# A change to a kernel

A Trainium2 kernel in raw Bass. Each change is traced through the code before it is run; then its result is given, and at the end why.

## The inputs

From the reference program:

~~~python
kernel_name = 'mk_xattn_ffn_d1_seqx_r8_4f8848'
~~~

The reference program's inputs, by name, type and shape:

~~~text
x: float32 [4, 256, 256]
ctx_1024: float32 [4, 256, 128]
L0_xattn_in_proj_w: float32 [256, 128]
L0_xattn_conv_w: float32 [256, 4]
L0_xattn_conv_b: float32 [256]
L0_xattn_x_proj_w: float32 [40, 256]
L0_xattn_dt_proj_w: float32 [256, 8]
L0_xattn_dt_proj_b: float32 [256]
L0_xattn_A_log: float32 [256, 16]
L0_xattn_D: float32 [256]
L0_ffn_sw1: float32 [2, 256, 176]
L0_ffn_sb1: float32 [2, 176]
L0_ffn_sw2: float32 [2, 176, 256]
L0_ffn_sb2: float32 [2, 256]
L0_ffn_rw1: float32 [32, 256, 176]
L0_ffn_rb1: float32 [32, 176]
L0_ffn_rw2: float32 [32, 176, 256]
L0_ffn_rb2: float32 [32, 256]
L0_ffn_router_w: float32 [256, 32]
L0_ffn_router_b: float32 [32]
~~~

## The kernel

This version passes the check below. Parts that the changes do not touch are left out, as marked.

~~~python
from contextlib import ExitStack
import concourse.bass as bass
from concourse import mybir
F32 = mybir.dt.float32
F32R = mybir.dt.float32r
BF16 = mybir.dt.bfloat16
ALU = mybir.AluOpType
ACT = mybir.ActivationFunctionType
AX = mybir.AxisListType
P = 128
B, L, DX = 4, 256, 256
DC_IN = 128
KD = DX // P
NS, DR, KC = 16, 8, 4
NR, NSH, HID, TOPK = 32, 2, 176, 6
NT_S = -(-NSH * HID // P)
NT_R = NR * HID // P
NT = NT_S + NT_R
PAIRS = [[0, 1], [2]] + [[t, t + 1] for t in range(NT_S, NT, 2)]
NP = len(PAIRS)
NPR = NT_R // 2
NC = NS // 2
GROW = 16
GEXP = P // GROW
NG = NR // GEXP
NPART = HID // GROW
NBC = 2 * NS
NXA = NBC + DR
EPS = 1e-5
LOWEST = -3.0e38
HUGE = 3.0e38
WCH = 4
NW = -(-NT // WCH)
WRING = 4
BRING = 4
PAR = {}
_at = 0
for _name, _n in (("win", DX), ("cw", KD * KC), ("cb", KD), ("xall", KD * NXA), ("dtw", DX), ("dtb", KD),
                  ("alog", KD * NS), ("dd", KD), ("rw", KD * NR), ("rb", NR), ("b1", NT), ("ident", P)):
    PAR[_name] = (_at, _at + _n)
    _at += _n
NPAR = _at
NPAR_EARLY = PAR["cb"][1]
ZB = 4
SKEW = 3
RING = 6
B2_AT = 4
SINGLE0 = NP - NPR
BURING = 4
UNITS = [(("bu", _c, _k), max(2 * _c + _k - 1, 0)) for _c in range(NC) for _k in range(KD)]
for _c in range(NC):
    for _k in range(KD):
        _u = 2 * _c + _k
        UNITS += [(("decay", _c, _k), max(_u - 1, 0)), (("scan", _c, _k), _u),
                  (("prod", _c, _k), _u), (("fold", _c, _k), _u)]
ZGATE = [("stats", 2), ("rs1", 3), ("nb1", 4), ("zz", 5), ("ez1", 6), ("ez2", 7), ("ez3", 8), ("zmul", 10)]
BACK = [("yfold", 16), ("x1", 17), ("mean", 18), ("centre", 19), ("sq", 19), ("var", 20), ("r2", 20), ("norm", 20), ("logits", 21),
        ("xh", 21), ("xl", 21), ("top", 21), ("ex", 22), ("gates", 22), ("turn", 23)]
THIS = UNITS + ZGATE + BACK
NEXT = [("xin", 14), ("cv0", 15), (("taps", 1, KC), 16), ("econv", 17), ("uclip", 17), ("usig", 18), ("u", 19), ("xall", 20),
        ("dtl", 21), ("dt", 21), ("sp", 22), ("over", 22), ("delta", 23)]
BEHIND = ("mean", "logits", "xall", "dt", "turn")
HEAD = [(("warm", None, 11), 0), ("xin", 0), ("cv0", 0), (("taps", 1, KC), 0), (("warm", "conv_done", 6), 0), ("econv", 0), ("uclip", 0),
        (("warm", "uclip_done", 6), 0), ("usig", 0), ("w1h", 0), ("w1l", 0), (("warm", "usig_done", 4), 0), ("u", 0), ("stats", 0), ("xall", 0),
        ("dtl", 0), ("w1h", 0), ("w1l", 0), ("dt", 0), ("sp", 0), ("over", 0), ("rs1", 0), ("w1h", 0), ("delta", 0), ("nb1", 0)]
HEAD += [(("bu", 0, _k), 0) for _k in range(KD)]
for _c in range(NC):
    HEAD += [(("decay", _c, _k), 0) for _k in range(KD)]
    HEAD += [(("bu", _c + 1, _k), 0) for _k in range(KD)] if _c + 1 < NC else []
    HEAD += [("w1l", 0)] if _c in (1, 3, 5, 6, 7) else []
    HEAD += [(n, 0) for n in ((), (), ("zz",), ("ez1",), ("ez2",), ("ez3",), (), ())[_c]]
    HEAD += [("w1h", 0)] if _c in (1, 2, 4, 5) else []
    HEAD += [("xin", 1), ("cv0", 1)] if _c == NC - 1 else []
    for _k in range(KD):
        HEAD += [(("scan", _c, _k), 0), (("prod", _c, _k), 0)]
    HEAD += [(("sum", _c - 1), 0)] if _c else []
HEAD += [("w1h", 0), ("w1l", 0), (("warm", None, 12), 0), (("sum", NC - 1), 0), ("w1h", 0), ("w1l", 0), ("w1h", 0), ("w1l", 0),
         (("warm", None, 14), 0), ("w1h", 0), ("zmul", 0), ("x1", 0), ("mean", 0), (("warm", None, 8), 0), (("taps", 1, 2), 1),
         ("centre", 0), ("sq", 0), ("w1l", 0), (("taps", 2, KC), 1), ("var", 0), ("w1h", 0), ("w1l", 0), ("r2", 0), ("econv", 1),
         (("warm", None, 24), 0), ("norm", 0), ("uclip", 1), ("xh", 0), ("logits", 0), ("usig", 1), ("xl", 0), ("top", 0),
         ("ex", 0), ("u", 1), ("gates", 0)]
OPEN = [[("xall", 1), ("dtl", 1)],
        [("dt", 1), ("sp", 1), ("over", 1), ("delta", 1)],
        [("spread", 0), ("turn", 0)] +
        [(n, 1) for n in (("bu", 0, 0), ("decay", 0, 0), ("bu", 0, 1), ("decay", 0, 1), ("bu", 1, 0), ("scan", 0, 0), ("prod", 0, 0),
                          ("decay", 1, 0), ("bu", 1, 1), ("scan", 0, 1), ("prod", 0, 1), ("decay", 1, 1), ("scan", 1, 0),
                          ("prod", 1, 0), ("fold", 1, 0), "stats")]]
SPLIT = []
BIG = 2.0 ** 63
def xattn_ffn_kernel(nc: bass.Bass, xT_d, xr_d, ctx_d, par_d, small_d, w1_d, w2_d, bc_d, gates_d, out_d):
    ctx = ExitStack()
    with ctx:
        def sb(name, shape, dt=F32):
            return ctx.enter_context(nc.sbuf_tensor(name, shape, dt))
        def ps(name, shape, dt=F32):
            return ctx.enter_context(nc.psum_tensor(name, shape, dt))
        def sem(name):
            return ctx.enter_context(nc.semaphore(name))
        xr = sb("xr", [P, 2, KD, DX])
        ctxT = sb("ctxT", [P, 2, L])
        par = sb("par", [P, NPAR])
        small = sb("small", [NR + NSH, DX])
        w1h = sb("w1h", [P, NT, KD * P], F32R)
        w1l = sb("w1l", [P, NT, KD * P], F32R)
        w2 = sb("w2", [P, RING, 2, DX])
        with nc.sbuf_tensor("bt", [P, BRING, 2, L], F32) as bt, nc.sbuf_tensor("ct", [P, BRING, 2, L], F32) as ct:
            pass
        w2l = sb("w2l", [P, 4, 2, DX], F32R)
        w2h = sb("w2h", [P, 4, 2, DX], F32R)
        gt = sb("gt", [P, NG, L])
        stage = sb("stage", [P, WRING, WCH * KD * P])
        def pv(name):
            return par[:, PAR[name][0]:PAR[name][1]]
        win, cb, dtb, dd, rb, b1, ident = (pv(n) for n in ("win", "cb", "dtb", "dd", "rb", "b1", "ident"))
        xall = pv("xall").rearrange("p (k m) -> p k m", k=KD)
# ... lines 116 to 126 left out
        rs1 = sb("rs1", [P, KD])
        nb1 = sb("nb1", [P, KD])
# ... lines 129 to 132 left out
        delta = sb("delta", [P, KD, L])
        du = sb("du", [P, KD, L])
        sz = sb("sz", [P, KD, L])
        bu = sb("bu", [P, BURING, 2 * L])
        pr = sb("pr", [P, KD, 2 * L])
        ya = sb("ya", [P, KD, 2 * L])
        x1 = sb("x1", [P, 2, KD, L])
        dtl = xd[NBC:NXA, :]
        sp, ez = e1, cv
        y = pr[:, :, 0:L]
        xs, sq = ya[:, :, L:2 * L], y
        wide = ya[:, :, 0:L]
        r2, n1, n2 = pr[:, 0, L:2 * L], pr[:, 1, L:2 * L], pr[:, 0, 0:L]
        xh = sb("xh", [P, 2, KD, L], F32R)
        xl = sb("xl", [P, 2, KD, L], F32R)
        lg = sb("lg", [P, 2, NR + 2])
        m8 = sb("m8", [P, 2, 8])
        nm = sb("nm", [P, 2])
        sink = sb("sink", [P, 1])
        rep = sb("rep", [P, 2, NR + 2])
        ex = sb("ex", [P, 2, NR])
        mask = sb("mask", [P, 2, NR])
        em = sb("em", [P, 2, NR])
        sm = sb("sm", [P, 2])
        rsm = sb("rsm", [P, 2])
        g34 = sb("g34", [P, 2, NR + NSH])
        gT = sb("gT", [NR + NSH, L])
        hg = sb("hg", [P, 4, 2, L])
        hh = sb("hh", [P, SKEW, 2, L], F32R)
        hl = sb("hl", [P, SKEW, 2, L], F32R)
        z = [ps(f"z{i}", [P, 2, L]) for i in range(ZB)]
        acc = ps("acc", [P, KD, L])
        dA = [ps(f"dA{k}", [P, 2, L]) for k in range(KD)]
        xdt, xc = dA
        misc = ps("misc", [P, 2, L])
        ld_early = sem("ld_early")
        ld_ctx, ld_par, ld_xr, ld_xT = (sem(n) for n in
                                                         ("ld_ctx", "ld_par", "ld_xr", "ld_xT"))
        ld_w1 = [sem(f"ld_w1_{i}") for i in range(WRING)]
        ld_b = [sem(f"ld_b_{i}") for i in range(BRING)]
        ld_c = [sem(f"ld_c_{i}") for i in range(BRING)]
        ld_w2 = [sem(f"ld_w2_{i}") for i in range(RING)]
        ld_g = [sem(f"ld_g_{i}") for i in range(2)]
        w1h_done, w1l_done = sem("w1h_done"), sem("w1l_done")
        dve_front_step, dve_z_step, dve_back_step, dve_router_step = (sem(n) for n in ("dve_front_step", "dve_z_step",
# ... lines 178 to 181 left out
        names = ["xin_done", "conv_done", "econv_done", "u_done", "xall_done", "dtl_done", "bc_spilled", "dt_done", "abs_done", "wide_done", "spread_done",
# ... lines 183 to 185 left out
                 "z_ready", "relu_done", "hg_done", "ot_done", "stored", "spilled", "lnvar_done", "aggr_done", "rs1_done", "nb1_done",
                 "cv0_done", "y_added", "uclip_done", "usig_done", "hh_done", "hl_done", "w2h_done", "w2l_done",
                 "l2_done", "ones_done"]
        S = {n: sem(n) for n in names}
        block = ctx.enter_context(nc.Block())
        def wait_w2(eng, b, p):
            eng.wait_ge(ld_w2[p % RING], b * (16 * NP // RING) + 16 * (p // RING + 1))
        def wait_bc(eng, ld, b, c):
            eng.wait_ge(ld[c % BRING], b * (16 * NC // BRING) + 16 * (c // BRING + 1))
        def flat(t):
            return t[:, :, :].rearrange("p a b -> p (a b)")
        class Steps:
            def __init__(self, eng, s, per):
                self.eng, self.s, self.n, self.per, self.base = eng, s, per, per, 0
            def start(self, b):
                assert self.n == self.per, self.n
                self.n, self.base = 0, b * self.per
            def did(self, ins):
                ins.then_inc(self.s, 1)
                self.n += 1
            def wait(self):
                self.eng.wait_ge(self.s, self.base + self.n)
            def then(self, ins):
                self.did(ins)
                self.wait()
        def run(eng, pair, step):
            def beside(b, p, this=True, later=True):
                return ([(n, b + 1) for n, at in THIS if this and at == p] +
                        [(n, b + 2) for n, at in NEXT if later and at == p])
            for name, b in HEAD:
                step(name, b)
            for p in range(SKEW):
                pair(0, p, OPEN[p])
            with eng.Fori(0, B - 2) as i:
                for p in range(SKEW, NP):
                    pair(i, p, beside(i, p))
                for p in range(SKEW):
                    pair(i + 1, p, beside(i + 1, p))
            for p in range(SKEW, NP):
                pair(B - 2, p, beside(B - 2, p, later=False))
            for p in range(SKEW):
                pair(B - 1, p, [])
            for p in range(SKEW, NP):
                pair(B - 1, p, [])
        def before(b, p, d):
            return (b, p - d) if p >= d else (b - 1, p - d + NP)
        def exists(b, p, d):
            return not (type(b) is int and b == 0 and p < d)
        def split(b, p):
            return p in SPLIT or (type(b) is int and b == B - 1)
        def nth_split(b, p):
            return b * len(SPLIT) + sum(split(b, q) for q in range(p + 1))
        def first(b):
            return type(b) is int and b == 0
        def xin(b):
            return z[ZB - 1] if type(b) is int and b == 1 else misc
        def newton(b):
            return (z[1][:, 0, :], z[2][:, 0, :]) if first(b) else (n1, n2)
        def products(b, c):
            return (pr, ya)[c % 2] if first(b) else (pr if c else ya)
        @block.sync
        def _(eng):
            eng.dma_start(par[:, 0:NPAR_EARLY], par_d[:, 0:NPAR_EARLY]).then_inc(ld_early, 16)
            eng.dma_start(ctxT[:, 0], ctx_d[:, 0]).then_inc(ld_early, 16)
            eng.dma_start(xr[:, 0], xr_d[:, 0]).then_inc(ld_xr, 16)
            eng.dma_start(par[:, NPAR_EARLY:], par_d[:, NPAR_EARLY:]).then_inc(ld_par, 16)
            eng.dma_start(small[:], small_d).then_inc(ld_par, 16)
            for b in range(2):
                eng.dma_start(x1[:, b], xT_d[:, :, b, :]).then_inc(ld_xT, 16)
            def load_w1(i):
                a, e = i * WCH, min(NT, (i + 1) * WCH)
                if i >= WRING:
                    eng.wait_ge(w1l_done, i - WRING + 1)
                eng.dma_start(stage[:, i % WRING, 0:(e - a) * KD * P].rearrange("p (t m) -> p t m", m=KD * P),
                              w1_d[:, a:e, :]).then_inc(ld_w1[i % WRING], 16)
            def spill_bc(b):
                eng.wait_ge(S["dtl_done"], b + 1)
                eng.dma_start(bc_d[b % 2], xd[0:NBC, :]).then_inc(S["bc_spilled"], 16)
            def load_bc(b, c):
                if b * NC + c >= BRING:
                    eng.wait_ge(S["prod_done"], (b * NC + c - BRING + 1) * KD)
                else:
                    eng.wait_ge(S["bc_spilled"], 16)
                if c == 0:
                    eng.wait_ge(S["bc_spilled"], 16 * b + 16)
                for row, dst, ld in ((2 * c, bt, ld_b), (NS + 2 * c, ct, ld_c)):
                    eng.dma_start(dst[:, c % BRING], bc_d[b % 2, row:row + 2, :].rearrange(
                        "(o n) l -> o n l", o=1).broadcast_to([P, 2, L])).then_inc(ld[c % BRING], 16)
            def load_w2(p):
                t, n = PAIRS[p][0], len(PAIRS[p])
                eng.dma_start(w2[:, p % RING, 0:n, :], w2_d[:, t:t + n, :]).then_inc(ld_w2[p % RING], 16)
            def load_xr(b):
                eng.dma_start(xr[:, b % 2], xr_d[:, b]).then_inc(ld_xr, 16)
            def store(b):
                eng.wait_ge(S["ot_done"], b + 2)
                eng.dma_start(out_d[:, :, b, :], x1[:, b % 2]).then_inc(S["stored"], 16)
            def next_w2(b, p):
                eng.wait_ge(S["l2_done"], b * NP + p + 1)
                load_w2((p + RING) % NP)
            def load_gates(b, half):
                for g in (2 * half, 2 * half + 1):
                    eng.dma_start(gt[:, g, :], gates_d[b % 2, g * GEXP:(g + 1) * GEXP, :].rearrange(
                        "(e o) l -> e o l", o=1).broadcast_to([GEXP, GROW, L])).then_inc(ld_g[half], 16)
            for i in range(3):
                load_w1(i)
# ... lines 291 to 313 left out
            for b in range(B):
# ... lines 315 to 317 left out
                if b:
                    eng.wait_ge(S["hg_done"], (b - 1) * NP + SINGLE0 + NPART)
                    load_gates(b, 0)
                    eng.wait_ge(S["hg_done"], b * NP)
                load_gates(b, 1)
                for p in range(NP):
# ... lines 324 to 335 left out
                    if p == SKEW + 4 and 0 < b < B - 1:
                        eng.wait_ge(S["stored"], 16 * b + 16)
                        eng.dma_start(x1[:, (b + 1) % 2], xT_d[:, :, b + 1, :]).then_inc(ld_xT, 16)
                    if p == 8 and b + 2 < B:
                        eng.wait_ge(S["zz_done"], b + 1)
# ... lines 341 to 353 left out
        def _(pe):
            def sum_states(c):
                for k in range(KD):
                    for j in range(2):
                        if j == 0:
                            pe.wait_ge(S["prod_done"], c * KD + k + 1)
                        mm = pe.matmul(acc[:, k, :], ident, (pr, ya)[c % 2][:, k, j * L:(j + 1) * L],
                                       start=c + k + j == 0, stop=c == NC - 1 and j == 1, skip_group_check=True)
                mm.then_inc(S["y_added"], 1)
            def step(name, b):
                if name[0] == "sum":
                    sum_states(name[1])
# ... lines 366 to 408 left out
                elif name == "spread":
# ... lines 410 to 414 left out
                    mm.then_inc(S["spread_done"], 1)
                elif name == "turn":
                    pe.wait_ge(S["g34_done"], b + 1)
                    if first(b):
                        pe.wait_ge(ld_g[0], 32)
                    for t in range(2):
                        mm = pe.matmul(misc[0:NR + NSH, 1, t * P:(t + 1) * P], g34[:, t, :], ident, start=True, stop=True)
                    mm.then_inc(S["turned"], 1)
                elif name == "logits":
                    pe.wait_ge(S["xs_done"], b + 1)
                    for t in range(2):
                        for k in range(KD):
                            mm = pe.matmul(misc[:, t, 0:NR], xs[:, k, t * P:(t + 1) * P], rw[:, k, :],
                                           start=k == 0, stop=k == KD - 1)
                    mm.then_inc(S["logits_done"], 1)
            def second_layer(b, p):
                if split(b, p):
                    pe.wait_ge(S["hl_done"], nth_split(b, p))
                    pe.wait_ge(S["w2l_done"], nth_split(b, p))
                else:
                    pe.wait_ge(S["hg_done"], b * NP + p + 1)
                    wait_w2(pe, b, p)
                if p == 0:
                    pe.wait_ge(S["ot_done"], b + 1)
                for i, t in enumerate(PAIRS[p]):
                    for k in range(KD):
                        one = slice(k * P, (k + 1) * P)
                        parts = [(w2[:, p % RING, i, one], hg[:, p % 4, i, :])]
                        if split(b, p):
                            lo, hi = w2l[:, p % 4, i, one], w2h[:, p % 4, i, one]
                            parts = [(lo, hh[:, p % SKEW, i, :]), (hi, hl[:, p % SKEW, i, :]),
                                     (hi, hh[:, p % SKEW, i, :])]
                        for n, (weights, h) in enumerate(parts):
                            last = p == NP - 1 and i + 1 == len(PAIRS[p]) and n + 1 == len(parts)
                            mm = pe.matmul(acc[:, k, :], weights, h, start=t + k + n == 0, stop=last,
                                           skip_group_check=True)
                mm.then_inc(S["l2_done"], 1)
                if p == B2_AT:
                    for k in range(KD):
                        pe.matmul(acc[:, k, :], b2x[:, k * P:(k + 1) * P], gT[:], start=False, stop=False,
                                  skip_group_check=True)
            def pair(b, p, beside):
                if p == 0:
                    pe.wait_ge(S["xl_done"], b + 1)
                if exists(b, p, ZB):
                    pe.wait_ge(S["hg_done"], b * NP + p - ZB + 1)
                for i, t in enumerate(PAIRS[p]):
                    if t % WCH == 0:
                        pe.wait_ge(w1l_done, t // WCH + 1)
                    for k in range(KD):
                        one = slice(k * P, (k + 1) * P)
                        xh_, xl_ = xh[:, b % 2, k, :], xl[:, b % 2, k, :]
                        pe.matmul(z[p % ZB][:, i, :], w1l[:, t, one], xh_, start=k == 0, stop=False)
                        pe.matmul(z[p % ZB][:, i, :], w1h[:, t, one], xl_, start=False, stop=False)
                        mm = pe.matmul(z[p % ZB][:, i, :], w1h[:, t, one], xh_, start=False, stop=k == KD - 1)
                mm.then_inc(S["z_ready"], 1)
                for name, at in beside:
                    if name not in BEHIND:
                        step(name, at)
                if exists(b, p, SKEW):
                    second_layer(*before(b, p, SKEW))
                for name, at in beside:
                    if name in BEHIND:
                        step(name, at)
            run(pe, pair, step)
            for p in range(NP - SKEW, NP):
                second_layer(B - 1, p)
        @block.scalar
        def _(act):
            fr, zs = Steps(act, act_front_step, 2), Steps(act, act_z_step, 3)
            act.preload_act_table_set("natural_log_exp_and_others")
            todo = list(range(NW))
            def split_w1(n):
                for i in todo[:n]:
                    a, e = i * WCH, min(NT, (i + 1) * WCH)
                    act.wait_ge(ld_w1[i % WRING], 16 * (i // WRING + 1))
                    act.activation(w1h[:, a:e, :].rearrange("p t m -> p (t m)"), stage[:, i % WRING, 0:(e - a) * KD * P],
                                   ACT.Copy).then_inc(w1h_done, 1)
                del todo[:n]
            def step(name, b):
                if name == "cv0":
                    fr.start(b)
                    if first(b):
                        act.wait_ge(ld_early, 32)
                    else:
                        act.wait_ge(S["ez_done"], b)
                    act.wait_ge(S["xin_done"], b + 1)
                    for k in range(KD):
                        ins = act.activation(cv[:, k, :], xin(b)[:, k, :], ACT.Identity, scale=cw[:, k, KC - 1:KC],
                                             bias=cb[:, k:k + 1])
                    ins.then_inc(S["cv0_done"], 1)
                elif name == "econv":
                    act.wait_ge(S["conv_done"], b + 1)
# ... lines 508 to 515 left out
                elif name == "dtl":
                    act.wait_ge(S["xall_done"], b + 1)
                    if not first(b):
                        act.wait_ge(S["bc_spilled"], 16 * b)
                        act.wait_ge(S["dt_done"], b)
                    act.activation(xd[:], xdt[0:NXA, 0, :], ACT.Copy).then_inc(S["dtl_done"], 1)
                elif name == "sp":
                    act.wait_ge(S["dt_done"], b + 1)
                    for k in range(KD):
                        ins = act.activation(sp[:, k, :], xdt[:, k, :], ACT.Abs, bias=dtb[:, k:k + 1])
                    ins.then_inc(S["abs_done"], 1)
                    act.wait_ge(S["abs_done"], b + 1)
                    fr.then(act.activation(sp[:], sp[:], ACT.Exp, scale=-1.0))
                    act.activation(sp[:], sp[:], ACT.Ln, bias=1.0).then_inc(S["sp_done"], 1)
                elif name[0] == "decay":
                    c, k = name[1:]
# ... lines 532 to 539 left out
                    for j in range(2):
                        n = k * NS + 2 * c + j
                        ins = act.activation(dA[k][:, j, 1:L], delta[:, k, 1:L], ACT.Exp,
                                             scale=aneg[:, n:n + 1])
                    ins.then_inc(S["da_ready"], 1)
                elif name == "w1h":
                    split_w1(1)
                elif name == "rs1":
                    zs.start(b)
                    act.wait_ge(S["aggr_done"], b + 1)
                    zs.then(act.activation(rs1[:], mv[:, :, 1], ACT.Ln, bias=epsc[:]))
                    act.activation(rs1[:], rs1[:], ACT.Exp, scale=-0.5).then_inc(S["rs1_done"], 1)
                elif name == "zz":
                    act.wait_ge(S["nb1_done"], b + 1)
                    for k in range(KD):
                        ins = act.activation(sz[:, k, :], xr[:, b % 2, k, :], ACT.Identity, scale=rs1[:, k:k + 1],
                                             bias=nb1[:, k:k + 1])
                    ins.then_inc(S["zz_done"], 1)
                elif name == "ez1":
                    act.wait_ge(S["zz_done"], b + 1)
# ... lines 560 to 567 left out
                elif name == "sq":
                    act.wait_ge(S["xc_done"], b + 1)
                    act.activation(sq, xc[:], ACT.Square).then_inc(S["sq_done"], 1)
                elif name == "r2":
                    act.wait_ge(S["var_done"], b + 1)
                    act.activation(r2, misc[:, 0, :], ACT.Ln, bias=epsc[:]).then_inc(S["lnvar_done"], 1)
                    act.wait_ge(S["lnvar_done"], b + 1)
                    act.activation(r2, r2, ACT.Exp, scale=-0.5).then_inc(S["r2_done"], 1)
                elif name == "xh":
                    act.wait_ge(S["xs_done"], b + 1)
                    act.activation(xh[:, b % 2], xs, ACT.Copy).then_inc(S["xh_done"], 1)
                elif name == "spread":
                    act.wait_ge(S["spread_done"], 1)
                    act.activation(gt[:, 0:2, :], misc[:], ACT.Copy).then_inc(ld_g[0], 32)
                elif name == "turn":
                    act.wait_ge(S["turned"], b + 1)
                    act.activation(gT[:], misc[0:NR + NSH, 1, :], ACT.Copy).then_inc(S["gates_done"], 1)
                elif name == "ex":
                    act.wait_ge(S["nm_done"], b + 1)
                    for t in range(2):
                        ins = act.activation(ex[:, t, :], lg[:, t, 0:NR], ACT.Exp, bias=nm[:, t:t + 1])
                    ins.then_inc(S["ex_done"], 1)
            def pair(b, p, beside):
                act.wait_ge(S["z_ready"], b * NP + p + 1)
                for i, t in enumerate(PAIRS[p]):
                    ins = act.activation(z[p % ZB][:, i, :], z[p % ZB][:, i, :], ACT.Relu, bias=b1[:, t:t + 1])
                ins.then_inc(S["relu_done"], 1)
                if exists(b, p, 1) and split(*before(b, p, 1)):
                    upper_h(*before(b, p, 1))
                if split(b, p):
                    n = len(PAIRS[p])
                    wait_w2(act, b, p)
                    act.activation(w2h[:, p % 4, 0:n, :], w2[:, p % RING, 0:n, :], ACT.Copy).then_inc(S["w2h_done"], 1)
                for name, at in beside:
                    step(name, at)
            def upper_h(b, p):
                n = len(PAIRS[p])
                act.wait_ge(S["hg_done"], b * NP + p + 1)
                act.activation(hh[:, p % SKEW, 0:n], hg[:, p % 4, 0:n], ACT.Copy).then_inc(S["hh_done"], 1)
            run(act, pair, step)
            act.wait_ge(S["l2_done"], B * NP - SKEW)
            upper_h(B - 1, NP - 1)
        @block.vector
        def _(dve):
            fr, zs = Steps(dve, dve_front_step, 7), Steps(dve, dve_z_step, 2)
            bk, own = Steps(dve, dve_back_step, 7), Steps(dve, dve_router_step, 10)
            dve.memset(ones[:], 1.0).then_inc(S["ones_done"], 1)
            dve.memset(epsc[:], EPS).then_inc(const_done, 1)
            dve.memset(meanw[:], 1.0 / DX).then_inc(const_done, 1)
            dve.memset(zeros, 0.0).then_inc(const_done, 1)
            dve.memset(lg[:], LOWEST).then_inc(S["ot_done"], 1)
            dve.memset(g34[:], 1.0 / NSH).then_inc(S["stored"], 16)
            def step(name, b):
                if name[0] == "taps":
                    if name[1] == 1:
                        fr.start(b)
                        if first(b):
                            dve.wait_ge(ld_early, 32)
                        dve.wait_ge(S["xin_done"], b + 1)
                        dve.wait_ge(S["cv0_done"], b + 1)
                    for s in range(*name[1:]):
                        if s > 1:
                            fr.wait()
                        for k in range(KD):
                            ins = dve.scalar_tensor_tensor(cv[:, k, s:], xin(b)[:, k, 0:L - s],
                                                           cw[:, k, KC - 1 - s:KC - s], cv[:, k, s:],
                                                           ALU.mult, ALU.add)
                            if s < KC - 1:
                                fr.did(ins)
                    if name[2] == KC:
                        ins.then_inc(S["conv_done"], 1)
                elif name == "uclip":
                    dve.wait_ge(S["econv_done"], b + 1)
                    dve.tensor_scalar(e1[:], e1[:], BIG, 1.0, ALU.min, ALU.add).then_inc(S["uclip_done"], 1)
                elif name == "u":
                    if first(b):
                        dve.wait_ge(ld_par, 32)
                        dve.wait_ge(aexp_done, 1)
                        dve.tensor_scalar(aneg[:], aneg[:], -1.0, None, ALU.mult).then_inc(aneg_done, 1)
                    dve.wait_ge(S["usig_done"], b + 1)
                    dve.tensor_tensor(u[:], cv[:], e1[:], ALU.mult).then_inc(S["u_done"], 1)
                elif name == "over":
                    dve.wait_ge(S["abs_done"], b + 1)
                    for k in range(KD):
                        fr.did(dve.tensor_scalar(xdt[:, k, :], xdt[:, k, :], dtb[:, k:k + 1], 0.0, ALU.add, ALU.max))
                elif name == "delta":
                    dve.wait_ge(S["sp_done"], b + 1)
                    fr.wait()
                    fr.then(dve.tensor_tensor(delta[:], xdt[:], sp[:], ALU.add))
                    dve.tensor_tensor(du[:], delta[:], u[:], ALU.mult).then_inc(S["delta_done"], 1)
                elif name[0] == "scan":
                    c, k = name[1:]
# ... lines 660 to 664 left out
                elif name[0] == "prod":
# ... lines 666 to 675 left out
                    dve.tensor_tensor(products(b, c)[:, k, :], flat(dA[k]), flat(ct[:, c % BRING]),
                                      ALU.mult).then_inc(S["prod_done"], 1)
                elif name == "stats":
                    zs.start(b)
# ... lines 680 to 684 left out
                    for k in range(KD):
                        ins = dve.bn_aggr(mv[:, k, :], st6[:, k, :])
                    ins.then_inc(S["aggr_done"], 1)
                elif name == "nb1":
                    dve.wait_ge(S["rs1_done"], b + 1)
                    dve.scalar_tensor_tensor(nb1[:], mv[:, :, 0], -1.0, rs1[:], ALU.mult,
                                             ALU.mult).then_inc(S["nb1_done"], 1)
                elif name == "zmul":
                    dve.wait_ge(S["ez_done"], b + 1)
                    dve.tensor_tensor(sz[:], sz[:], misc[:], ALU.mult).then_inc(S["zmul_done"], 1)
                elif name == "x1":
                    bk.start(b)
# ... lines 697 to 707 left out
                    bk.then(dve.tensor_tensor(xc[:], xc[:], sz[:], ALU.mult))
                    dve.tensor_tensor(x1[:, b % 2], xc[:], x1[:, b % 2], ALU.add).then_inc(S["x1_done"], 1)
                elif name == "centre":
                    dve.wait_ge(S["mean_done"], b + 1)
                    dve.tensor_tensor(xc[:], x1[:, b % 2], misc[:, 0:1, :].broadcast_to([P, KD, L]),
                                      ALU.subtract).then_inc(S["xc_done"], 1)
                elif name == "norm":
# ... lines 715 to 720 left out
                    dve.tensor_tensor(xs, xc[:], n2.rearrange("p (o l) -> p o l", o=1).broadcast_to([P, KD, L]),
                                      ALU.mult).then_inc(S["xs_done"], 1)
                elif name == "xl":
                    dve.wait_ge(S["xh_done"], b + 1)
                    dve.tensor_tensor(xl[:, b % 2], xs, xh[:, b % 2].bitcast(F32), ALU.subtract).then_inc(S["xl_done"], 1)
                elif name == "top":
# ... lines 727 to 733 left out
                    own.wait()
                    dve.tensor_scalar(nm[:], m8[:, :, 0], -1.0, None, ALU.mult).then_inc(S["nm_done"], 1)
                elif name == "gates":
                    own.then(dve.memset(m8[:, :, TOPK:8], LOWEST))
# ... lines 738 to 741 left out
                    own.then(dve.tensor_tensor(mask[:], rep[:, :, 0:NR], lg[:, :, 0:NR], ALU.not_equal))
                    dve.wait_ge(S["ex_done"], b + 1)
                    own.then(dve.tensor_tensor(em[:], ex[:], mask[:], ALU.mult))
                    own.then(dve.tensor_reduce(sm[:], em[:], AX.X, ALU.add))
                    own.then(dve.reciprocal(rsm[:], sm[:]))
                    if first(b):
                        for t in range(2):
                            ins = dve.tensor_scalar(wide[:, t, :].rearrange("p (e o) -> p e o", o=GROW),
                                                    em[:, t, 0:2 * GEXP].rearrange("p (e o) -> p e o", o=1).broadcast_to(
                                                        [P, 2 * GEXP, GROW]), rsm[:, t:t + 1], None, ALU.mult)
                        ins.then_inc(S["wide_done"], 1)
                    for t in range(2):
                        ins = dve.tensor_scalar(g34[:, t, 0:NR], em[:, t, :], rsm[:, t:t + 1], None, ALU.mult)
                    ins.then_inc(S["g34_done"], 1)
            def pair(b, p, beside):
                dve.wait_ge(S["relu_done"], b * NP + p + 1)
                n = len(PAIRS[p])
                if p >= SINGLE0:
                    half = (p - SINGLE0) // NPART
                    dve.wait_ge(ld_g[half], (b + 1) * 32)
                    ins = dve.tensor_tensor(hg[:, p % 4], z[p % ZB][:], gt[:, 2 * half:2 * half + 2, :], ALU.mult)
                else:
                    ins = dve.tensor_scalar(hg[:, p % 4, 0:n], z[p % ZB][:, 0:n, :], 1.0 / NSH, None, ALU.mult)
                ins.then_inc(S["hg_done"], 1)
                if exists(b, p, 1) and split(*before(b, p, 1)):
                    lower_h(*before(b, p, 1))
                if p == SKEW - 1 and exists(b, p, SKEW):
                    final(*before(b, p, SKEW)[:1])
                for name, at in beside:
                    step(name, at)
            def lower_h(b, p):
                n = len(PAIRS[p])
                dve.wait_ge(S["hh_done"], nth_split(b, p))
                dve.tensor_tensor(hl[:, p % SKEW, 0:n], hg[:, p % 4, 0:n], hh[:, p % SKEW, 0:n].bitcast(F32),
                                  ALU.subtract).then_inc(S["hl_done"], 1)
            def final(b):
                dve.wait_ge(S["l2_done"], b * NP + NP)
                dve.tensor_tensor(x1[:, b % 2], acc[:], x1[:, b % 2], ALU.add).then_inc(S["ot_done"], 1)
            run(dve, pair, step)
            dve.wait_ge(S["l2_done"], B * NP - SKEW)
            lower_h(B - 1, NP - 1)
            final(B - 1)
        @block.gpsimd
        def _(pool):
            todo = list(range(NW))
            def split_w1(n):
                for i in todo[:n]:
                    a, e = i * WCH, min(NT, (i + 1) * WCH)
                    pool.wait_ge(w1h_done, i + 1)
                    pool.tensor_tensor(w1l[:, a:e, :].rearrange("p t m -> p (t m)"),
                                       stage[:, i % WRING, 0:(e - a) * KD * P],
                                       w1h[:, a:e, :].rearrange("p t m -> p (t m)").bitcast(F32),
                                       ALU.subtract).then_inc(w1l_done, 1)
                del todo[:n]
            def step(name, b):
                if name == "w1l":
                    split_w1(1)
                elif name[0] == "bu":
                    c, k = name[1:]
                    r = (c * KD + k) % BURING
                    if c == 0:
                        pool.wait_ge(S["delta_done"], b + 1)
                    if c * KD + k >= BURING or not first(b):
                        pool.wait_ge(S["scan_done"], (b * NC + c) * KD + k + 1 - BURING)
                    wait_bc(pool, ld_b, b, c)
                    pool.tensor_tensor(bu[:, r, :].rearrange("p (j l) -> p j l", j=2), bt[:, c % BRING],
                                       du[:, k:k + 1, :].broadcast_to([P, 2, L]), ALU.mult).then_inc(S["bu_done"], 1)
                elif name[0] == "fold":
                    c, k = name[1:]
                    if c:
                        pool.wait_ge(S["prod_done"], (b * NC + c) * KD + k + 1)
                        if c > 1:
                            pool.wait_ge(S["y_folded"], ((b - 1) * NC + c - 2) * KD + k + 1)
                        pool.tensor_tensor(ya[:, k, :], ya[:, k, :], pr[:, k, :], ALU.add).then_inc(S["y_folded"], 1)
                elif name == "yfold":
                    for k in range(KD):
                        pool.wait_ge(S["y_folded"], ((b - 1) * NC + NC - 2) * KD + k + 1)
                        pool.tensor_tensor(y[:, k, :], ya[:, k, 0:L], ya[:, k, L:2 * L],
                                           ALU.add).then_inc(S["y_folded"], 1)
            def pair(b, p, beside):
                for name, at in beside:
                    step(name, at)
                if split(b, p):
                    n = len(PAIRS[p])
                    pool.wait_ge(S["w2h_done"], nth_split(b, p))
                    pool.tensor_tensor(w2l[:, p % 4, 0:n, :], w2[:, p % RING, 0:n, :],
                                       w2h[:, p % 4, 0:n, :].bitcast(F32), ALU.subtract).then_inc(S["w2l_done"], 1)
            run(pool, pair, step)
def kernel(**inputs):
# ... lines 831 to 833 left out
    def get(n):
        return np.asarray(inputs[n])
    def halves(a):
        return a.reshape((KD, P) + a.shape[1:]).swapaxes(0, 1)
# ... lines 838 to 848 left out
    w2 = np.zeros((NT * P, DX), f32)
# ... lines 850 to 855 left out
    w2 = w2.reshape(NT, P, DX).transpose(1, 0, 2)
    xp = halves(xa["x_proj_w"].T)
    par = np.zeros((P, NPAR), f32)
    def put(name, a):
        par[:, PAR[name][0]:PAR[name][1]] = a.reshape(P, -1)
# ... lines 861 to 886 left out
    args = [nc.dram_tensor(k, a.shape, mybir.dt.from_np(a.dtype), kind="ExternalInput").ap() for k, a in arrays.items()]
    out = nc.dram_tensor("out_0", (P, KD, B, L), F32, kind="ExternalOutput").ap()
    bc = nc.dram_tensor("bc", (2, 2 * NS, L), F32).ap()
    gates = nc.dram_tensor("gates", (2, NR, L), F32).ap()
# ... lines 891 to 895 left out
~~~

## The check

Each version is built for the chip and then run in the instruction-level simulator with its race detector on. The run must end, and the outputs must be finite and agree with the reference within bounds. A version can fail by a data race, a semaphore race, a deadlock, NaN or inf, wrong values, a read of memory that it has not written, or a refusal by the build. The simulator fills memory that was never written with NaN and refuses most reads of bytes that still belong to an earlier tile. The race detector takes semaphore waits and drains, with what follows from them, as order. Queue order serves between TensorE's matmuls and transposes, except in the row-tile case below; on another engine it does not order a compute instruction's write after an earlier compute instruction's read, whatever the distance. It also counts as data races, when nothing orders them, two engines on one PSUM bank and 32-partition quadrant, reads included; two matmuls from different row tiles of one tiling mode into one bank and quadrant; and two Pool instructions in which different Q7 cores both read or both write the same 16 partitions, the cores being counted from each operand's start partition. A wait on an engine's compute instruction covers its earlier compute instructions. Most reads of SBUF or PSUM bytes last written under another tensor's name are refused, padding included.

## Change 1, to the kernel above

~~~diff
--- before.py
+++ after.py
@@ -42,7 +42,9 @@
 NPAR = _at
 NPAR_EARLY = PAR["cb"][1]
 ZB = 4
-SKEW = 3
+SKEW = 4
+LAG = 3
+HB = 6
 RING = 6
 B2_AT = 4
 SINGLE0 = NP - NPR
@@ -54,12 +56,13 @@
         UNITS += [(("decay", _c, _k), max(_u - 1, 0)), (("scan", _c, _k), _u),
                   (("prod", _c, _k), _u), (("fold", _c, _k), _u)]
 ZGATE = [("stats", 2), ("rs1", 3), ("nb1", 4), ("zz", 5), ("ez1", 6), ("ez2", 7), ("ez3", 8), ("zmul", 10)]
-BACK = [("yfold", 16), ("x1", 17), ("mean", 18), ("centre", 19), ("sq", 19), ("var", 20), ("r2", 20), ("norm", 20), ("logits", 21),
+BACK = [("yfold", 16), ("x1", 17), ("mean", 18), ("centre", 18), ("sq", 19), ("var", 19), ("r2", 20), ("norm", 20), ("logits", 21),
         ("xh", 21), ("xl", 21), ("top", 21), ("ex", 22), ("gates", 22), ("turn", 23)]
 THIS = UNITS + ZGATE + BACK
-NEXT = [("xin", 14), ("cv0", 15), (("taps", 1, KC), 16), ("econv", 17), ("uclip", 17), ("usig", 18), ("u", 19), ("xall", 20),
-        ("dtl", 21), ("dt", 21), ("sp", 22), ("over", 22), ("delta", 23)]
-BEHIND = ("mean", "logits", "xall", "dt", "turn")
+NEXT = [("xin", 14), ("cv0", 15), (("taps", 1, KC), 16), ("econv", 17), ("uclip", 17), ("usig", 18), ("u", 19), ("xall", 19),
+        ("dtl", 20), ("dt", 21), ("sp", 22), ("over", 22), ("delta", 23)]
+BEHIND = ("var", "logits", "xall", "dt", "turn")
+EARLY = ("mean",)
 HEAD = [(("warm", None, 11), 0), ("xin", 0), ("cv0", 0), (("taps", 1, KC), 0), (("warm", "conv_done", 6), 0), ("econv", 0), ("uclip", 0),
         (("warm", "uclip_done", 6), 0), ("usig", 0), ("w1h", 0), ("w1l", 0), (("warm", "usig_done", 4), 0), ("u", 0), ("stats", 0), ("xall", 0),
         ("dtl", 0), ("w1h", 0), ("w1l", 0), ("dt", 0), ("sp", 0), ("over", 0), ("rs1", 0), ("w1h", 0), ("delta", 0), ("nb1", 0)]
@@ -84,7 +87,8 @@
         [("spread", 0), ("turn", 0)] +
         [(n, 1) for n in (("bu", 0, 0), ("decay", 0, 0), ("bu", 0, 1), ("decay", 0, 1), ("bu", 1, 0), ("scan", 0, 0), ("prod", 0, 0),
                           ("decay", 1, 0), ("bu", 1, 1), ("scan", 0, 1), ("prod", 0, 1), ("decay", 1, 1), ("scan", 1, 0),
-                          ("prod", 1, 0), ("fold", 1, 0), "stats")]]
+                          ("prod", 1, 0), ("fold", 1, 0), "stats")],
+        [(n, 1) for n in (("bu", 2, 0), ("decay", 2, 0), ("scan", 1, 1), ("prod", 1, 1), ("fold", 1, 1), "rs1")]]
 SPLIT = []
 BIG = 2.0 ** 63
 def xattn_ffn_kernel(nc: bass.Bass, xT_d, xr_d, ctx_d, par_d, small_d, w1_d, w2_d, bc_d, gates_d, out_d):
@@ -157,9 +161,9 @@
         rsm = sb("rsm", [P, 2])
         g34 = sb("g34", [P, 2, NR + NSH])
         gT = sb("gT", [NR + NSH, L])
-        hg = sb("hg", [P, 4, 2, L])
-        hh = sb("hh", [P, SKEW, 2, L], F32R)
-        hl = sb("hl", [P, SKEW, 2, L], F32R)
+        hg = sb("hg", [P, HB, 2, L])
+        hh = sb("hh", [P, LAG, 2, L], F32R)
+        hl = sb("hl", [P, LAG, 2, L], F32R)
         z = [ps(f"z{i}", [P, 2, L]) for i in range(ZB)]
         acc = ps("acc", [P, KD, L])
         dA = [ps(f"dA{k}", [P, 2, L]) for k in range(KD)]
@@ -235,6 +239,8 @@
             return p in SPLIT or (type(b) is int and b == B - 1)
         def nth_split(b, p):
             return b * len(SPLIT) + sum(split(b, q) for q in range(p + 1))
+        def final_batch(b):
+            return type(b) is int and b == B - 1
         def first(b):
             return type(b) is int and b == 0
         def xin(b):
@@ -439,11 +445,11 @@
                 for i, t in enumerate(PAIRS[p]):
                     for k in range(KD):
                         one = slice(k * P, (k + 1) * P)
-                        parts = [(w2[:, p % RING, i, one], hg[:, p % 4, i, :])]
+                        parts = [(w2[:, p % RING, i, one], hg[:, p % HB, i, :])]
                         if split(b, p):
                             lo, hi = w2l[:, p % 4, i, one], w2h[:, p % 4, i, one]
-                            parts = [(lo, hh[:, p % SKEW, i, :]), (hi, hl[:, p % SKEW, i, :]),
-                                     (hi, hh[:, p % SKEW, i, :])]
+                            parts = [(lo, hh[:, p % LAG, i, :]), (hi, hl[:, p % LAG, i, :]),
+                                     (hi, hh[:, p % LAG, i, :])]
                         for n, (weights, h) in enumerate(parts):
                             last = p == NP - 1 and i + 1 == len(PAIRS[p]) and n + 1 == len(parts)
                             mm = pe.matmul(acc[:, k, :], weights, h, start=t + k + n == 0, stop=last,
@@ -453,6 +459,7 @@
                     for k in range(KD):
                         pe.matmul(acc[:, k, :], b2x[:, k * P:(k + 1) * P], gT[:], start=False, stop=False,
                                   skip_group_check=True)
+            held = []
             def pair(b, p, beside):
                 if p == 0:
                     pe.wait_ge(S["xl_done"], b + 1)
@@ -468,16 +475,32 @@
                         pe.matmul(z[p % ZB][:, i, :], w1h[:, t, one], xl_, start=False, stop=False)
                         mm = pe.matmul(z[p % ZB][:, i, :], w1h[:, t, one], xh_, start=False, stop=k == KD - 1)
                 mm.then_inc(S["z_ready"], 1)
-                for name, at in beside:
-                    if name not in BEHIND:
+                if final_batch(b):
+                    if p >= LAG:
+                        second_layer(b, p - LAG)
+                    else:
+                        for q in range(p, LAG + 1 if p + 1 == LAG else p + 1):
+                            second_layer(b - 1, NP - SKEW + q)
+                elif first(b) and p < SKEW:
+                    for name, at in beside:
                         step(name, at)
-                if exists(b, p, SKEW):
-                    second_layer(*before(b, p, SKEW))
-                for name, at in beside:
-                    if name in BEHIND:
-                        step(name, at)
+                elif p % 2 == 0:
+                    for name, at in beside:
+                        if name in EARLY:
+                            step(name, at)
+                    held[:] = beside
+                else:
+                    for name, at in held + beside:
+                        if name not in BEHIND + EARLY:
+                            step(name, at)
+                    for d in (SKEW + 1, SKEW):
+                        if exists(b, p, d):
+                            second_layer(*before(b, p, d))
+                    for name, at in held + beside:
+                        if name in BEHIND:
+                            step(name, at)
             run(pe, pair, step)
-            for p in range(NP - SKEW, NP):
+            for p in range(NP - LAG, NP):
                 second_layer(B - 1, p)
         @block.scalar
         def _(act):
@@ -603,9 +626,9 @@
             def upper_h(b, p):
                 n = len(PAIRS[p])
                 act.wait_ge(S["hg_done"], b * NP + p + 1)
-                act.activation(hh[:, p % SKEW, 0:n], hg[:, p % 4, 0:n], ACT.Copy).then_inc(S["hh_done"], 1)
+                act.activation(hh[:, p % LAG, 0:n], hg[:, p % HB, 0:n], ACT.Copy).then_inc(S["hh_done"], 1)
             run(act, pair, step)
-            act.wait_ge(S["l2_done"], B * NP - SKEW)
+            act.wait_ge(S["l2_done"], B * NP - LAG)
             upper_h(B - 1, NP - 1)
         @block.vector
         def _(dve):
@@ -754,31 +777,32 @@
                         ins = dve.tensor_scalar(g34[:, t, 0:NR], em[:, t, :], rsm[:, t:t + 1], None, ALU.mult)
                     ins.then_inc(S["g34_done"], 1)
             def pair(b, p, beside):
+                at = LAG if final_batch(b) else SKEW
+                if p == at and exists(b, p, NP):
+                    final(b - 1)
                 dve.wait_ge(S["relu_done"], b * NP + p + 1)
                 n = len(PAIRS[p])
                 if p >= SINGLE0:
                     half = (p - SINGLE0) // NPART
                     dve.wait_ge(ld_g[half], (b + 1) * 32)
-                    ins = dve.tensor_tensor(hg[:, p % 4], z[p % ZB][:], gt[:, 2 * half:2 * half + 2, :], ALU.mult)
+                    ins = dve.tensor_tensor(hg[:, p % HB], z[p % ZB][:], gt[:, 2 * half:2 * half + 2, :], ALU.mult)
                 else:
-                    ins = dve.tensor_scalar(hg[:, p % 4, 0:n], z[p % ZB][:, 0:n, :], 1.0 / NSH, None, ALU.mult)
+                    ins = dve.tensor_scalar(hg[:, p % HB, 0:n], z[p % ZB][:, 0:n, :], 1.0 / NSH, None, ALU.mult)
                 ins.then_inc(S["hg_done"], 1)
                 if exists(b, p, 1) and split(*before(b, p, 1)):
                     lower_h(*before(b, p, 1))
-                if p == SKEW - 1 and exists(b, p, SKEW):
-                    final(*before(b, p, SKEW)[:1])
                 for name, at in beside:
                     step(name, at)
             def lower_h(b, p):
                 n = len(PAIRS[p])
                 dve.wait_ge(S["hh_done"], nth_split(b, p))
-                dve.tensor_tensor(hl[:, p % SKEW, 0:n], hg[:, p % 4, 0:n], hh[:, p % SKEW, 0:n].bitcast(F32),
+                dve.tensor_tensor(hl[:, p % LAG, 0:n], hg[:, p % HB, 0:n], hh[:, p % LAG, 0:n].bitcast(F32),
                                   ALU.subtract).then_inc(S["hl_done"], 1)
             def final(b):
                 dve.wait_ge(S["l2_done"], b * NP + NP)
                 dve.tensor_tensor(x1[:, b % 2], acc[:], x1[:, b % 2], ALU.add).then_inc(S["ot_done"], 1)
             run(dve, pair, step)
-            dve.wait_ge(S["l2_done"], B * NP - SKEW)
+            dve.wait_ge(S["l2_done"], B * NP - LAG)
             lower_h(B - 1, NP - 1)
             final(B - 1)
         @block.gpsimd
~~~

### Trace

1. The hunks in order.
 - SKEW goes from 3 to 4, with LAG=3 and HB=6 new. This moves the peel boundaries in `run` and the sync test `p == SKEW + 4`.
 - centre, var, xall and dtl each move one pair earlier. BEHIND gains var and loses mean, and EARLY holds mean.
 - OPEN gains a fourth list.
 - hg gets HB slots; hh and hl get LAG slots.
 - `final_batch` is new.
 - The `second_layer` indices become HB and LAG.
 - PE `pair` runs second layers in twos on odd p, with `held`.
 - The ACT and DVE tails wait for `B * NP - LAG`.
 - DVE `final` moves from after hg at p=2 to the head of the pair, at p=4 (p=3 in the last batch), under `exists(b, p, NP)`.

2. Constants. NT_S=3, NT_R=44, NT=47. PAIRS gives 1+1+22, so NP=24, SINGLE0=2 and NPART=11. B=4. The loop takes i=0 and 1, each doing (i, 4..23) and then (i+1, 0..3). After it come (2, 4..23), (3, 0..3) and (3, 4..23).

3. OPEN[3] against THIS at p=3. Entries with 2c+k-1=3 are bu(2,0) and decay(2,0). Those with u=3 are scan, prod and fold (1,1), and rs1 is at 3. The new list holds exactly these six, for batch 1.

4. Does every second layer run once, in order? In the loop, p=5 runs pairs 0 and 1, p=7 runs 2 and 3, and p=23 runs 18 and 19. The next batch's p=1 runs 20 and 21, and p=3 runs 22 and 23. In batch 3, p=0 runs 20, p=1 runs 21 and p=2 runs 22 and 23 of batch 2. From p=3 it runs p-3, and the tail runs 21..23. Each runs once.

5. Are six hg slots enough? DVE writes hg(p) after relu(p), hence after z_ready(p), and that wait covers PE's earlier instructions. For even p, pair p-1 has run second layers through p-5. For odd p, pair p-2 has run through p-6. Slot p%6 last belonged to p-6, so it is free. At the change to batch 3, (3,2) reuses the slot of (2,20), which ran at (3,0). 24 is a multiple of 6, so the ring holds across batches.

6. hh and hl with LAG=3. hh(p) is written at ACT pair p+1 after z_ready(p+1), by which point PE has run second_layer(p-3). The tail waits l2_done 93, which covers pair 20 of batch 3, the previous owner of slot 2. These rings are sound.

7. Do the deferred PE steps lock up?
 - mean runs at p=18 after z(18) and needs x1 from DVE pair 17. centre follows on DVE 18.
 - sq (ACT 19) follows xc_done. var and xall run at PE 19 after second layers 14 and 15, and need sq (ACT 19) and u (DVE 19).
 - dtl at ACT 20 needs xall. r2 needs var. logits and dt run at PE 21.
 - turn at PE 23 needs g34 from DVE 22.
 
 None of these waits on something queued behind itself. Writes to misc still follow chains: taps → x1 → mean → centre → sq → var → r2 → norm → logits. Sync lines 324 to 335 are left out, so the interleaving of `next_w2` with the bc loads cannot be traced.

8. DVE `final` at its new place: when does `if p == at and exists(b, p, NP): final(b - 1)` run? For batch 0 it ought not to run. `exists` is `not (type(b) is int and b == 0 and p < d)`. Pairs (0, 0..3) are issued with an int b, but p=4 is not among them. Pair (0,4) is the first pair of the Fori body, where b is `i`, not an int. Is it suppressed there? `type(b) is int` is false, so `exists` returns True, and `final_batch(i)` is False, so `at`=4. The body therefore contains `final(i - 1)` and executes it on trip i=0.

9. Previously `final` sat at p=2. In the loop that pair belonged to `i + 1`, so the argument was i>=0, and the int batch 0 was excluded. That protection is gone. The calls are now final(-1), final(0), final(1), final(2), final(3): five instead of four.

10. Consequences of final(-1). `dve.wait_ge(S["l2_done"], b * NP + NP)` becomes (-1)*24+24=0, so it passes at once. The instruction reads acc and x1[:, 1] (-1 modulo 2), writes x1[:, 1] and increments ot_done. At this point acc is not a second-layer result; its last group is the batch 0 state sum.

11. Does something order that acc read against PE? PE pair 5 issues second_layer(0,0), which starts with writes to acc. Its waits are hg_done 1 and ot_done `b + 1` = 1, and the memset of lg already supplies that ot_done. z(5) before it waits hg_done 5-4+1=2. DVE's final(-1) comes after hg(3), at hg_done 4, and before hg(4). None of PE's waits covers a DVE instruction after hg(1); z(5) is issued once hg_done is 2. The second layers of pair 5 thus need only hg(0) and hg(1), plus weights. Could another step in pair 5 cover it? PE pairs 4 and 5 carry only bu, decay, scan, prod, fold, nb1 and zz for batch 1, none with a printed PE action. So the PE write of acc and the DVE read of acc are unordered: one PSUM bank and quadrant, two engines.

12. The extra increment also spoils later waits. After the memset ot_done is 1, and final(-1) makes it 2. `store(0)` waits `b + 2` = 2, so it may copy x1[:, 0] before final(0), which is a DMA read against a DVE write. second_layer(1,0) waits ot_done 2, again already met, so its acc write is unordered with final(0)'s acc read. If the run went on, x1[:, 1], holding batch 1's input, would also carry the stray state sum, giving wrong values.

13. Could a negative index be refused first? x1[:, (i-1)%2] uses a modulo whose handling of -1 in the builder is not printed, so no verdict rests on it. The waits are counted by DVE alone and increase, so there is no lock from the extra count.

14. Ranking. The rings, split buffers and step order hold. The `exists` guard fails for the symbolic trip i=0, and that is certain on every run. It is met first as the unordered acc accesses between DVE's stray `final` and PE's second_layer(0,0). Wrong output values would be the later symptom. The forecast is a failure by data race.

Verdict before the run: it fails with a data race (chance of passing: 5 in 100).

### Result

The version failed with a data race.

~~~text
PsumBankConflict: PSUM bank conflict (core 0): DVE READ(acc) and the earlier PE WRITE(acc) both use PSUM bank 4, partitions 0-31, and nothing orders them: the earlier instruction is PE instruction #247 and engine DVE is only synchronized with PE instructions through #185.
Prior Instruction I-772 :  PE Matmult out=[dt.float32@acc_set+256:[[512, 128], [1, 256]]] in=[dt.float32@hg_set+1792:[[3072, 128], [1, 256]], dt.float32@w2_set+1920:[[3072, 128], [1, 128]]] start_tensor_calc=False stop_tensor_calc=False tile_size=(128, 128) tile_position=(0, 0)  update:S[l2_done]++1
Current Instruction I-3485 : DVE TensorTensor out=[dt.float32@x1_set:R[DVE_tmp_3492][[1024, 128], [1, 512]]] in=[dt.float32@acc_set:[[512, 128], [1, 512]], dt.float32@x1_set:R[DVE_tmp_3492][[1024, 128], [1, 512]]] op=AluOpType.add  update:S[ot_done]++1
~~~

## Trying a fix

Steps 8 to 11 found it: the symbolic trip i=0 runs final(-1). The I-3485 read of acc meets I-772, slot 3's l2_done matmul, which hg_done 4 releases. The repair can attach final to batch b's pair 3, where b is i + 1 or the integer 0.

~~~diff
--- before.py
+++ after.py
@@ -778,6 +778,5 @@
                     ins.then_inc(S["g34_done"], 1)
             def pair(b, p, beside):
-                at = LAG if final_batch(b) else SKEW
-                if p == at and exists(b, p, NP):
+                if p == LAG and final_batch(b):
                     final(b - 1)
                 dve.wait_ge(S["relu_done"], b * NP + p + 1)
@@ -794,4 +793,6 @@
                 for name, at in beside:
                     step(name, at)
+                if p == SKEW - 1 and exists(b, p, SKEW) and not final_batch(b):
+                    final(b - 1)
             def lower_h(b, p):
                 n = len(PAIRS[p])
~~~

The end of pair 3 is the same place in the DVE order as the head of pair 4, but the loop reaches it with i + 1. The calls become final(0) to final(3), so ot_done again counts finished batches and second_layer(b, 0) waits for the right one. PE issues layers 22 and 23 in pair 3 without needing hg(4), so no lock is seen. The left-out sync lines, with their stores and bc loads, remain the main risk. Chance of passing: 85 in 100.

The patched version failed with a data race.

~~~text
RaceCondition: Single-core race (core 0)
READ(cv) without proper synchronization with prior op WRITE(cv) which is Activation instruction #257, but this READ is only synchronized with Activation instructions through #253.
Prior Instruction I-2637 : ACT Activation wait:S[u_done]>=R[Activation_tmp_2605] out=[dt.float32@cv_set:[[512, 128], [1, 512]]] in=[dt.float32@sz_set:[[512, 128], [1, 512]], 0, -1, 0] func=ActivationFunctionType.Exp  update:S[act_z_step]++1
Current Instruction I-2654 : ACT Activation wait:S[act_z_step]>=5 out=[dt.float32@cv_set:[[512, 128], [1, 512]]] in=[dt.float32@cv_set:[[512, 128], [1, 512]], 1, 1, 0] func=ActivationFunctionType.Ln  update:S[act_z_step]++1
~~~

### A second try, on top of the first

The run got past the acc conflict; a second fault that it hid now shows. I-2654, the Ln over cv, waits for act_z_step>=5, a literal, while I-2637, the Exp it reads, waits on a register. ACT's zs counts 3 a batch: rs1 one, the Exp the second, so the wait is 3b + 2, and 5 fits only batch 1. zs.start sets that base in rs1. With SKEW at 4, rs1 of batch 1 is issued from OPEN[3] with an integer, and the loop's ez steps at pairs 6 to 8 keep its base of 3. On trip i=1 the need is 8. After the loop, the base would still name i. The base must come from the ez steps' own b. Setting it in ez1 keeps rs1 at pair 3. No other printed Steps user straddles the boundary.

~~~diff
--- before.py
+++ after.py
@@ -580,4 +580,5 @@
                     ins.then_inc(S["zz_done"], 1)
                 elif name == "ez1":
+                    zs.base = b * zs.per
                     act.wait_ge(S["zz_done"], b + 1)
                     act.wait_ge(S["u_done"], b + 1)
~~~

In the loop ez1 now has b = i + 1, so the Ln waits for 3(i + 1) + 2, which is 5 and then 8; after the loop batch 3 waits for 11. The running n stays 1 from rs1 and reaches 3, so the assert in start still holds. The left-out ez lines likely use only this counter. The final batch and the left-out sync order have perhaps not been reached yet and remain the risk. Chance of passing: 80 in 100.

The patched version passed the check.

The pass confirms both patches together, in the simulator; the first alone failed on the second fault, and nothing was run on a chip. They cure both faults: `final` keeps its place in the DVE order, and ez1 takes its base from its own b, so no overlap is given up. Starting rs1 within the same loop body as ez1 should also serve. The first try's "b is i + 1 or the integer 0" omits the integer 3. The second try's count of three is borne out by the printed `Steps(act, act_z_step, 3)` and by the two increments in the message; that the ez steps use `zs` in no other way rests on left-out lines.

## Why change 1 failed

The rule that decides the first fault comes from the message and the check: two engines on one PSUM bank and quadrant need an order. Before change 1 `p == SKEW - 1` protected `final`: that pair was peeled for batch 0 and reached in the loop as `i + 1`.

The second fault turns on the check's rule that queue order does not serve on ACT, so a read of an earlier write needs a wait that covers it or an explicit drain between them. A `Steps` base is a number or an expression in `i` set when the code is built, so a step that uses it needs a base that names its own batch: `start` belongs to the same trip, or the step sets the base anew, as the second patch does. Before the change rs1 at p=3 and the ez steps shared one body, with one symbolic b.

A chip is harmed by the first fault: the Trainium skill's PSUM page measures PSUM_COLLISION and wrong reads for this engine pairing, and the stray sum would corrupt x1.

The trace in hindsight. The forecast was right, by the real cause of the first fault. Step 8 decided it: the symbolic trip i=0 escapes `exists`; step 10 adds the wait of 0.

Step 10 is false in "At this point acc is not a second-layer result": in the reported run PE had already written second layers 0 to 3 of batch 0, so acc held their partial sum. Step 12's "stray state sum" shares that error.

Step 14 names second_layer(0,0); the reported pair is second_layer(0,3), equally unordered.

The trace missed the second fault. Step 3 matched rs1 in OPEN[3] with THIS by name and pair, but did not ask which base the later ez steps would inherit.

Step 12's extra ot_done increment is sound from the code (not run alone); the patched version lacks it.

The first result settles step 13's doubt: the negative batch index builds. Step 7 left the sync queue open on left-out lines; the patched version's pass shows no lock there.

To carry over. When a loop's peel boundary moves, recheck each build-time guard such as `type(b) is int and b == 0` at the pairs that now fall in the symbolic body, and compute the first trip's arguments and wait values. Recheck too each counter base that one step sets and a later step uses: if the boundary now lies between them, the base is that of another trip.
